# A change to a kernel

A Trainium2 kernel in raw Bass. Each change is traced through the code before it is run; then its result is given, and at the end why.

## The inputs

From the reference program:

~~~python
kernel_name = 'mk_gnn_preln_d1_gnn_r8_af5081'
_drawn_inputs = setup_inputs
def setup_inputs(seed: int=0):
    np.random.seed(seed)
    _w = jnp.asarray
    def _rec_inputs():
        import jax
        import jax.numpy as jnp
        _gk = jax.random.key(seed)
        x = -0.000202 + 1 * jax.random.normal(jax.random.fold_in(_gk, 1), (12500, 128), jnp.float32)
        src = jax.random.randint(jax.random.fold_in(_gk, 2), (200000,), 0, 12500, jnp.int32)
        dst = jax.random.randint(jax.random.fold_in(_gk, 3), (200000,), 0, 12500, jnp.int32)
        _o = jnp.argsort(dst, stable=True)
        src = src[_o]
        dst = dst[_o]
        return (x, src, dst)
    x, src, dst = _rec_inputs()
    def _L0_gnn_setup():
        import jax, jax.numpy as jnp
        import numpy as np
        N, E, F, H, L = (6250, 75000, 128, 128, 5)
        key = jax.random.key(seed)
        ks = jax.random.split(key, 16)
        s = 1.0 / np.sqrt(H)
        u = lambda k, shape: jax.random.uniform(k, shape, jnp.float32, -s, s)
        return {'x': jax.random.normal(ks[0], (N, F), jnp.float32), 'edge_index': jax.random.randint(ks[1], (2, E), 0, N, jnp.int64), 'enc_w1': u(ks[2], (H, F)), 'enc_b1': u(ks[3], (H,)), 'enc_w2': u(ks[4], (H, H)), 'enc_b2': u(ks[5], (H,)), 'conv_w': u(ks[6], (L, H, H)), 'gru_wih': u(ks[7], (3 * H, H)), 'gru_whh': u(ks[8], (3 * H, H)), 'gru_bih': u(ks[9], (3 * H,)), 'gru_bhh': u(ks[10], (3 * H,)), 'dec_w1': u(ks[11], (H, H)), 'dec_b1': u(ks[12], (H,)), 'dec_w2': u(ks[13], (F, H)), 'dec_b2': u(ks[14], (F,))}
    _L0_gnn_all = _L0_gnn_setup()
    _L0_gnn_in = {k: v for k, v in _L0_gnn_all.items() if k in ('enc_w1', 'enc_b1', 'enc_w2', 'enc_b2', 'conv_w', 'gru_wih', 'gru_whh', 'gru_bih', 'gru_bhh', 'dec_w1', 'dec_b1', 'dec_w2', 'dec_b2')}
    del _L0_gnn_all
    return {'x': x, 'src': src, 'dst': dst, 'L0_gnn_enc_w1': _L0_gnn_in['enc_w1'], 'L0_gnn_enc_b1': _L0_gnn_in['enc_b1'], 'L0_gnn_enc_w2': _L0_gnn_in['enc_w2'], 'L0_gnn_enc_b2': _L0_gnn_in['enc_b2'], 'L0_gnn_conv_w': _L0_gnn_in['conv_w'], 'L0_gnn_gru_wih': _L0_gnn_in['gru_wih'], 'L0_gnn_gru_whh': _L0_gnn_in['gru_whh'], 'L0_gnn_gru_bih': _L0_gnn_in['gru_bih'], 'L0_gnn_gru_bhh': _L0_gnn_in['gru_bhh'], 'L0_gnn_dec_w1': _L0_gnn_in['dec_w1'], 'L0_gnn_dec_b1': _L0_gnn_in['dec_b1'], 'L0_gnn_dec_w2': _L0_gnn_in['dec_w2'], 'L0_gnn_dec_b2': _L0_gnn_in['dec_b2']}
def setup_inputs(seed=0):
    import zlib
    import numpy as np
    out = dict(_drawn_inputs(seed))
    spreads = {}
    factors = {'L0_gnn_enc_w1': 3.444,
     'L0_gnn_enc_b1': 5.835,
     'L0_gnn_enc_w2': 3.867,
     'L0_gnn_enc_b2': 9.198,
     'L0_gnn_conv_w': 4.2,
     'L0_gnn_gru_wih': 2.715,
     'L0_gnn_gru_whh': 21.298,
     'L0_gnn_gru_bih': 200.0,
     'L0_gnn_gru_bhh': 200.0,
     'L0_gnn_dec_b1': 8.0,
     'L0_gnn_dec_b2': 4.985}
    for name, (base, spread) in spreads.items():
        noise = np.random.default_rng([zlib.crc32(name.encode()), seed]).standard_normal(out[name].shape)
        drawn = base * np.exp(spread * noise) if base else spread * noise
        out[name] = jnp.asarray(drawn.astype(out[name].dtype))
    for name, factor in factors.items():
        out[name] = (out[name] * factor).astype(out[name].dtype)
    return out
~~~

## The kernel

This version passes the check below. Parts that the changes do not touch are left out, as marked.

~~~python
from contextlib import ExitStack
import concourse.bass as bass
from concourse import mybir
P = 128
F32 = mybir.dt.float32
F32R = mybir.dt.float32r
BF16 = mybir.dt.bfloat16
FP16 = mybir.dt.float16
U8 = mybir.dt.uint8
U16 = mybir.dt.uint16
I16 = mybir.dt.int16
I32 = mybir.dt.int32
# ... lines 13 to 17 left out
LAYERS = 5
H = 128
EPS = 1e-5
X_PARTS = 4
CHUNK = 512
J = CHUNK // P
CHUNKS = -(-N_NODES // CHUNK)
LAST = CHUNKS - 1
LAST_J = -(-(N_NODES - LAST * CHUNK) // P)
NODES_PAD = LAST * CHUNK + LAST_J * P
BLOCKS = NODES_PAD // P
TILES = -(-N_EDGES // P)
GT = 8
GROUPS = -(-TILES // GT)
GROUP_NODES = NODES_PAD // GROUPS
TILE_NODES = GROUP_NODES // GT
MARGIN = 64
ROWS = P
# ... lines 36 to 38 left out
STEPS = CHUNK // GROUP_NODES
ITER_TILES = STEPS * GT
TAIL_GROUPS = GROUPS - LAST * STEPS
SLOTS = 4
TILE_COLS = CHUNKS * ITER_TILES
GROUP_COLS = CHUNKS * STEPS
SUM_COLS = CHUNK + MARGIN
DENSE_CHUNKS = 14
FIRST_DENSE = 10
PIECE = 7
PIECES = BLOCKS // PIECE
# ... lines 50 to 52 left out
PORTIONS = PIECES // 2
PORTION = 2 * PIECE
AHEAD, FRONT, LIGHT = 6, 12, 7
FIRST_BUILT, FIRST_STRIP, FIRST_PORTION = 6, 9, 0
SUB = 4
SUBS = DENSE_CHUNKS * CHUNK // SUB
SET = 4
SET_PAIRS = SET // 2
PAIR_NODES = 2 * SUB
CHUNK_PAIRS = CHUNK // PAIR_NODES
CHUNK_SETS = CHUNK_PAIRS // SET_PAIRS
ALL_PAIRS = DENSE_CHUNKS * CHUNK_PAIRS
SETS = DENSE_CHUNKS * CHUNK_SETS
EIGHTH = 64
EIGHTHS = CHUNK // EIGHTH
HALF = EIGHTH // 2
EIGHTH_PAIRS = EIGHTH // PAIR_NODES
ALL_EIGHTHS = DENSE_CHUNKS * EIGHTHS
ROW = PIECE * EIGHTH
# ... lines 72 to 90 stand in the diff
W_BLOCKS = 15
W_LATER = 7
B_ENC1, B_ENC2, B_IH, B_HH, B_DEC1 = 0, 1, 2, 5, 8
B_COLS = 9
R, Z, N = 0, 1, 2
# ... lines 96 to 100 left out
N_FLAGS = 5
def tiles_of(c, s):
    return min(GT, TILES - (c * STEPS + s) * GT) if isinstance(c, int) else GT
def in_turn(a, b):
# ... lines 105 to 107 left out
    return [(first, x) for _, first, x in sorted(both)]
def in_stages(*stages, between=None):
    for number in range(CHUNKS + len(stages) - 1):
# ... lines 111 to 119 left out
class Stage:
    def __init__(self, layer):
        self.layer = layer
        self.first = layer == 0
# ... lines 124 to 129 left out
        first, end = (self.c0 - 1, STEPS - 1), (LAST, TAIL_GROUPS - 1)
# ... lines 131 to 164 left out
        before = AHEAD if step < 0 else self.pieces_to(step - 1)
# ... lines 166 to 168 left out
    def spread_gru(self):
        ready = [(self.strip_end(i) + 2, i) for i in range(self.dense)]
        ready += [((d + 1) * STEPS + (2 if d < self.gathered_chunks - 1 else 1), self.dense + d) for d in range(self.gathered_chunks)]
        self.gru_at, at = {}, -3
        for step, chunk in sorted(ready) + [(self.steps, LAST)]:
            at = self.gru_at[chunk] = max(step, at + 3)
# ... lines 175 to 180 left out
    def gathered(self, c, s):
        if not isinstance(c, int):
            at = self.c0 + 1
# ... lines 184 to 190 left out
    def piece(self, i, p):
        if not self.first and isinstance(i, int) and i == 0:
# ... lines 193 to 198 left out
    def pieces_loaded(self, i, p):
        return (i + self.strips) * (16 * PIECES // 2) + 16 * (p // 2 + 1)
    def old_loaded(self, d, kind):
        return d * 16 + 16 * (self.old[kind] + 1)
def gnn(nc, x, src, dst, dst_next, firsts, group_firsts, dst_rows, windows, weights, biases, dec_b2, out):
    table = [nc.dram_tensor(f"table{i}", (NODES_PAD, 2 * H), F32, kind="Internal").ap() for i in range(2)]
# ... lines 205 to 211 stand in the diff
            return rows[0:LAST * CHUNK, :].rearrange("(c j p) f -> c p j f", p=P, j=J)[c, :, :, :]
        return rows[LAST * CHUNK:NODES_PAD, :].rearrange("(j p) f -> p j f", p=P)
    def by_tile(tile, j, f=H):
        return tile[:, 0:j * f].rearrange("p (j f) -> p j f", f=f)
    ctx = ExitStack()
    with ctx:
        def sb(name, shape, dt=F32):
            return ctx.enter_context(nc.sbuf_tensor(name, shape, dt))
        def ps(name):
            return ctx.enter_context(nc.psum_tensor(name, [P, CHUNK], F32))
        def sem(name):
            return ctx.enter_context(nc.semaphore(name))
        w = sb("w", [P, W_BLOCKS * H])
# ... lines 225 to 242 left out
        strip_sum = sb("strip_sum", [P, CHUNK])
        h_old = [sb("h_old0", [P, CHUNK]), sb("h_old1", [P, CHUNK])]
# ... lines 245 to 258 left out
        room = early_room.enter_context(nc.sbuf_tensor("room", [P, ROOM + HOT_ROOM], F32))
# ... lines 260 to 263 left out
        messages = sb("messages", [P, SLOTS, GT, 2, H], F32R)
        selection = sb("selection", [P, 2, GT, ROWS], F32R)
        taken = [0]
        def carve(elements, dt=F32, size=4):
            at = taken[0]
            taken[0] += (elements * size + 3) // 4
            assert taken[0] <= ROOM
            piece = room[:, at:taken[0]]
            return piece if dt is F32 else piece.bitcast(dt)
# ... lines 273 to 282 left out
        tile_f = carve(DENSE_CHUNKS)
        tile_i = carve(DENSE_CHUNKS, I32)
        start_f = carve(DENSE_CHUNKS)
        start_i = carve(DENSE_CHUNKS, I32)
        grain_i = carve(DENSE_CHUNKS, I32)
# ... lines 288 to 299 left out
        cols_i = carve(WINDOW, I32)
        group_firsts_i = carve(GROUP_COLS, I32)
        group_first = carve(GROUP_COLS)
# ... lines 303 to 311 stand in the diff
        eighth_words = BLOCKS * EIGHTH // 4
# ... lines 313 to 328 stand in the diff
        dst_next_all_room = carve(max(TILE_COLS, SUBS), I32)
        dst_next_all = dst_next_all_room[:, 0:TILE_COLS]
        t_key = dst_next_all_room[:, 0:SUBS].bitcast(F32)
        limits_i = carve(SUBS, I32)
        t_in = limits_i.bitcast(F32)
        dst_i_room = carve(max(TILE_COLS, SUBS), I32)
        dst_i = dst_i_room[:, 0:TILE_COLS]
        src_i = carve(TILE_COLS, I32)
        limits = carve(SUBS)
        base_f = limits[:, 0:TILE_COLS]
# ... lines 339 to 345 stand in the diff
        edges_of = edges.rearrange("p (k i e) -> p k i e", i=2, e=P)
        agg_ps = [ps("agg_ps0"), ps("agg_ps1")]
        placed_ps = [agg[:, PLACE:PLACE + WINDOW] for agg in agg_ps]
        cols_ps = [agg[:, PLACE + WINDOW:CHUNK] for agg in agg_ps]
        r_ps, z_ps = ps("r_ps"), ps("z_ps")
        four_ps = ctx.enter_context(nc.psum_tensor("four_ps", [P, 4 * CHUNK], F32))
        hn_ps, table_ps, dec_ps, strip_ps = (four_ps[:, i * CHUNK:(i + 1) * CHUNK] for i in range(4))
        tr_ps, enc1_ps, enc2_ps = r_ps, z_ps, hn_ps
        key_ps = [dec_ps, strip_ps]
        fold_ps = [agg_ps[1], strip_ps]
        count_banks = [hn_ps, table_ps, dec_ps]
# ... lines 357 to 359 left out
        fold_stored = sem("fold_stored")
# ... lines 361 to 373 left out
        keys_turned = sem("keys_turned")
# ... lines 375 to 377 left out
        keys_loaded = [sem("keys_loaded0"), sem("keys_loaded1")]
# ... lines 379 to 415 left out
        counts_out = sem("counts_out")
# ... lines 417 to 421 left out
        strip_out = sem("strip_out")
# ... lines 423 to 433 left out
        g_src = [sem(f"g_src{i}") for i in range(LAYERS)]
        g_gathered = [sem(f"g_gathered{i}") for i in range(LAYERS)]
        g_step = [sem(f"g_step{i}") for i in range(LAYERS)]
        g_product = [sem(f"g_product{i}") for i in range(LAYERS)]
        g_scattered = [sem(f"g_scattered{i}") for i in range(LAYERS)]
# ... lines 439 to 453 left out
        def _(sp):
            for to, of in ((dst_i, dst), (first_i, firsts), (group_firsts_i, group_firsts), (dst_next_all, dst_next)):
                sp.dma_start(to, of).then_inc(edges_loaded, 16)
# ... lines 457 to 479 left out
            sp.wait_ge(fold_out, LAYERS)
            sp.dma_start(folded.rearrange("l p e -> p l e"), fold_stage).then_inc(fold_stored, 16)
            sp.wait_ge(fold_stored, 16)
# ... lines 483 to 498 left out
            def load_old(c, j, buffer, last_use):
# ... lines 500 to 502 left out
                sp.dma_start(h_old[buffer][:, 0:j * P], states[c, :, 0:j * P]).then_inc(h_loaded[buffer], 16)
            def new_state(layer, v, n, c, j):
                if layer < LAYERS - 1:
# ... lines 506 to 508 left out
            def new_table(layer, v, n, c, j):
                if layer < LAYERS - 1:
                    store_table((layer + 1) % 2, v + CHUNKS, c, j)
                else:
                    store_out(n, c, j)
            def store_eighth(e):
                sp.wait_ge(counts_out, (e + 1) * EIGHTH_PAIRS)
                c, q = divmod(e, EIGHTHS)
# ... lines 517 to 524 stand in the diff
                    for u in range(2):
                        sp.wait_ge(counts_stored[u], 16 * (i + 1) * EIGHTHS // 2)
                sp.dma_start(raw[:, p % 2, :, :].rearrange("p q e -> p (q e)"), adjacency[i, :, k.piece(i, p), :]).then_inc(raw_loaded[p % 2], 16)
            def load_portion(layer, portion, stored):
# ... lines 529 to 534 left out
            def next_portion(k, portion):
                if k.layer < LAYERS - 1:
# ... lines 537 to 539 left out
            def next_portions(k, step):
                late = k.late_portion()
                for portion in range(PORTIONS - 1):
                    used = (k.dense - 1) * PIECES + 2 * portion + 2
# ... lines 544 to 547 left out
            def first_layer(k):
# ... lines 549 to 556 left out
                sp.wait_ge(keys_out, KEY_BANKS)
                sp.dma_start(keys, edge_keys).then_inc(keys_stored, 16)
# ... lines 559 to 648 left out
            def general():
                def one_chunk(layer, c, j):
# ... lines 651 to 654 left out
                    sp.dma_start(h_old[0][:, 0:j * P], states[c, :, 0:j * P]).then_inc(h_loaded[0], 16)
# ... lines 656 to 672 left out
        def _(pool):
# ... lines 674 to 677 left out
            const(nc.gpsimd.iota(limits_i, pattern=[[SUB, SUBS]], base=0, channel_multiplier=0))
            const(nc.gpsimd.iota(limit_i, pattern=[[CHUNK, DENSE_CHUNKS]], base=0, channel_multiplier=SUB))
# ... lines 680 to 682 left out
            const(nc.gpsimd.iota(h_old[0][:, 0:KEYS].bitcast(I32), pattern=[[1, KEYS]], base=1, channel_multiplier=0))
# ... lines 684 to 694 left out
            assert n_consts[0] == N_CONSTS
            pool.wait_ge(tiles_found, 1)
            for i in range(DENSE_CHUNKS):
# ... lines 698 to 703 stand in the diff
            def gather_half(k, c, half, steps):
                pool.wait_ge(src_staged, c * 2 + (k.half + half + 1))
                pool.sem_inc(turns[0], 1)
                for s in steps:
# ... lines 708 to 710 left out
                    for t in range(tiles_of(c, s)):
                        at = s * GT + t
                        nc.gpsimd.indirect_dma_start(
                            messages[:, slot, t, :, :].rearrange("p i f -> p (i f)").bitcast(F32), None, table[k.layer % 2],
                            bass.IndirectOffsetOnAxis(ap=src_stage[:, at:at + 1], axis=0)).then_inc(gathered[slot], 16)
# ... lines 716 to 725 left out
            def general():
                def one_tile(layer, t):
# ... lines 728 to 736 left out
                    nc.gpsimd.indirect_dma_start(sums, bass.IndirectOffsetOnAxis(ap=tile_index[:, 0:1], axis=0),
                                                 tile_sums, None, compute_op=ALU.add).then_inc(g_scattered[layer], 16)
# ... lines 739 to 747 left out
        def _(act):
            for to, of in ((src_i, src), (w[:, :], weights), (b[:, :], biases), (b2_row, dec_b2)):
                act.dma_start(to, of).then_inc(loaded, 16)
            for layer in range(LAYERS):
                act.wait_ge(fold_sum, layer + 1)
                nc.scalar.activation(fold_stage[:, layer, :], fold_ps[layer % 2][:, 0:3 * H], ACT.Copy).then_inc(fold_out, 1)
# ... lines 754 to 774 left out
            def first_table(c, j):
                act.wait_ge(table_sum, c + 1)
                wait(act, first_tables_stored[c % 2], c // 2 * 16)
                nc.scalar.activation(first_halves[c % 2][:, 0:j, 0, :], by_tile(table_ps, j), ACT.Copy).then_inc(table_hi, 1)
            in_stages(take_transposes, take_first, take_second, first_table)
# ... lines 780 to 798 stand in the diff
                act.wait_ge(gates_ps, 4 * v + 1)
                wait(act, gru, 5 * v)
                nc.scalar.activation(gate_r[:, 0:n], r_ps[:, 0:n], ACT.Sigmoid, bias=b_rz[:, R:R + 1]).then_inc(gates_rz, 1)
# ... lines 802 to 807 left out
            def make_table(v, j, rows=table_ps):
                act.wait_ge(table_sum, v + (CHUNKS + 1))
                act.wait_ge(table_stored, 16 * (v + CHUNKS))
                nc.scalar.activation(by_half[:, 0:j, 0, :], by_tile(rows, j), ACT.Copy).then_inc(table_hi, 1)
# ... lines 812 to 821 left out
                nc.scalar.activation(out_stage[:, 0:j * P], out_stage[:, 0:j * P], ACT.Sigmoid).then_inc(dec_sig, 1)
            def count_edges(q):
                eighth, j = divmod(q, EIGHTH_PAIRS)
# ... lines 825 to 832 stand in the diff
                act.wait_ge(raw_loaded[p % 2], k.pieces_loaded(i, p))
                if k.first:
                    wait(act, unit_used, unit - (len(UNITS) - 1))
                else:
                    wait(act, unit_used, unit - (RING_UNITS - 1))
                if k.layer == 1 and i == 0 and u == 0:
                    if p == 0:
                        act.wait_ge(unit_used, k.strips * STRIP_UNITS)
                    if p == 1:
                        act.wait_ge(hot, SETS)
                        for side in range(2):
                            act.wait_ge(counts_stored[side], 16 * ALL_EIGHTHS // 2)
                to = counts[:, 0 if k.first else p % 2, a:e, :].rearrange("p k (q d) -> p k q d", d=EIGHTH)
                nc.scalar.activation(to, raw[:, p % 2, :, a * EIGHTH:e * EIGHTH].rearrange("p q (k d) -> p k q d", d=EIGHTH),
                                     ACT.Copy).then_inc(expanded, 1)
            def expand(k, i, p):
                for u in range(len(UNITS)):
# ... lines 850 to 857 stand in the diff
                    gates(v, j)
                if t == 2:
                    candidate(v, j)
# ... lines 861 to 954 left out
        def _(dve):
            n_prep = [0]
            def done(instruction):
                n_prep[0] += 1
                instruction.then_inc(prep, 1)
                dve.wait_ge(prep, n_prep[0])
# ... lines 961 to 978 left out
            def stats_of(c, j):
                for t in range(j):
                    last = ops.bn_stats(stats[:, bass.ds(c * J + t, 1), :].rearrange("p a s -> p (a s)"),
# ... lines 982 to 996 left out
            ops.scalar_tensor_tensor(out=ln_b, in0=ln_a, scalar=0.25, in1=ln_b, op0=ALU.mult, op1=ALU.add).then_inc(ln_var, 1)
            dve.wait_ge(ln_std, 1)
            done(ops.reciprocal(rstd, ln_b))
            def normalize(c, j):
                wait(dve, transposed, c)
                for t in range(j):
                    at = c * J + t
                    one = bass.ds(at, 1)
                    last = ops.tensor_scalar(x_norm[:, t * H:(t + 1) * H], x_rows[:, bass.ds(at * H, H)],
                                             mean[:, one], rstd[:, one], ALU.subtract, ALU.mult)
                last.then_inc(normed, 1)
# ... lines 1008 to 1013 left out
            def edges_of_subs(number):
                if number == 0:
                    done(ops.tensor_copy(dst_f, dst_i))
                if number == 1:
                    dve.wait_ge(tile_dsts_loaded, 16 * DENSE_CHUNKS)
# ... lines 1019 to 1046 left out
                if number == 11:
                    dve.wait_ge(loaded, 16 * N_LOADS)
                    done(ops.tensor_copy(src_all[:, :], src_i))
                    done(ops.tensor_tensor(b_rz[:, :], b[:, B_IH:B_IH + 2], b[:, B_HH:B_HH + 2], ALU.add))
                if number == 12:
                    dve.wait_ge(windows_loaded, 16 * DENSE_CHUNKS)
                    done(ops.tensor_copy(by_sub(t_u), edges_of[:, :, 1, :]))
                if number == 13:
                    done(ops.tensor_tensor(by_sub(t_u), by_sub(t_u), along(limit, P), ALU.subtract))
                if number == 14:
                    done(ops.tensor_reduce(flags[:, 3:4], by_sub(t_u)[:, :, P - 1], AX_X, ALU.min))
                    done(ops.tensor_scalar(flags[:, 3:4], flags[:, 3:4], float(SUB), None, ALU.is_lt))
                if number == 15:
                    done(ops.tensor_scalar(t_in, t_u, 0.0, None, ALU.is_ge))
                if number == 16:
                    done(ops.scalar_tensor_tensor(out=t_in, in0=t_u, scalar=float(SUB), in1=t_in, op0=ALU.is_lt, op1=ALU.mult))
                if number == 17:
                    done(ops.tensor_scalar(by_sub(t_key.bitcast(I32)), edges_of[:, :, 0, :], 7, None, ALU.arith_shift_right))
# ... lines 1065 to 1078 stand in the diff
            dve.wait_ge(flags_sum, 1)
            ops.tensor_copy(n_outside[:, :], agg_ps[1][0:1, 0:1]).then_inc(n_ready, 1)
            def stage(k, c):
                wait(dve, selected, c * STEPS + k.group)
                ops.tensor_copy(dst_stage[:, :], dst_rel[:, bass.ds(c * ITER_TILES, ITER_TILES)]).then_inc(dst_staged, 1)
                dve.wait_ge(dst_staged, c + (k.iteration + 1))
            def select(k, c, s):
                wait(dve, placed, c * STEPS + (k.group + s - 1))
                n = tiles_of(c, s)
                at = s * GT
                ops.tensor_tensor(selection[:, s % 2, 0:n, :], on_each(cols_ps[s % 2].bitcast(BF16), n),
                                  along(dst_stage[:, at:at + n], ROWS), ALU.is_equal).then_inc(selected, 1)
# ... lines 1091 to 1097 left out
            def stage_src(c, half):
                n = SLOTS * GT
                at = half * n
                ops.tensor_copy(src_stage[:, at:at + n], src_all[:, bass.ds(c * ITER_TILES + at, n)]).then_inc(src_staged, 1)
            def combine(k, c, s):
# ... lines 1103 to 1106 left out
                ops.tensor_reduce(rows[:, :], agg_ps[s % 2][:, 0:2 * H].rearrange("p (i f) -> p f i", i=2), AX_X, ALU.add).then_inc(combined, 1)
                if (s + 1) % SLOTS == 0 and not (isinstance(c, int) and c == LAST):
                    stage_src(c + 1, s // SLOTS)
            def add(k, c, s, sum_used=None):
# ... lines 1111 to 1114 left out
                at = s * GROUP_NODES
                if s == 0:
# ... lines 1117 to 1119 left out
                    ops.tensor_tensor(chunk_sum[:, whole:CHUNK], running[:, whole:CHUNK], part[:, 0:MARGIN], ALU.add).then_inc(chunk_moved, 1)
                    ops.tensor_copy(chunk_sum[:, 0:whole], running[:, 0:whole]).then_inc(chunk_moved, 1)
                    dve.wait_ge(chunk_moved, c * 2 + 2 * k.move0)
                    ops.tensor_tensor(running[:, 0:MARGIN], running[:, CHUNK:SUM_COLS], part[:, MARGIN:OLD], ALU.add).then_inc(agg_added, 1)
                else:
                    cols = running[:, at - MARGIN:at + MARGIN]
                    ops.tensor_tensor(cols, cols, part[:, 0:OLD], ALU.add).then_inc(agg_added, 1)
                ops.tensor_copy(running[:, at + MARGIN:at + MARGIN + GROUP_NODES], part[:, OLD:WINDOW]).then_inc(agg_added, 1)
# ... lines 1128 to 1137 left out
            def add_second_dense(k, c):
# ... lines 1139 to 1141 left out
                ops.tensor_tensor(running[:, 0:MARGIN], running[:, 0:MARGIN], placed_ps[0][:, MARGIN:OLD], ALU.add).then_inc(agg_added, 1)
                ops.tensor_copy(running[:, MARGIN:MARGIN + GROUP_NODES], placed_ps[0][:, OLD:WINDOW]).then_inc(agg_added, 1)
            def before_candidate(v, j, hn=hn_ps, i_n=r_ps):
# ... lines 1145 to 1148 left out
                ops.scalar_tensor_tensor(out=pre_n[:, 0:n], in0=hn[:, 0:n], scalar=b[:, B_HH + N:B_HH + N + 1],
                                         in1=gate_r[:, 0:n], op0=ALU.add, op1=ALU.mult).then_inc(gru, 1)
                dve.wait_ge(gru, 5 * v + 1)
                dve.wait_ge(gates_ps, 4 * v + 4)
                ops.tensor_tensor(pre_n[:, 0:n], pre_n[:, 0:n], i_n[:, 0:n], ALU.add).then_inc(gru, 1)
            def after_candidate(layer, v, n, j, h):
# ... lines 1155 to 1161 left out
                ops.tensor_tensor(diff[:, 0:to], diff[:, 0:to], gate_z[:, 0:to], ALU.mult).then_inc(gru, 1)
# ... lines 1163 to 1166 left out
                else:
                    dve.wait_ge(state_stored, 16 * CHUNKS * LAYERS)
                    dve.wait_ge(table_sum, CHUNKS * LAYERS)
                    wait(dve, relu_ready, n)
                ops.tensor_tensor(h_new[:, 0:to], diff[:, 0:to], gate_n[:, 0:to], ALU.add).then_inc(gru, 1)
            def add_bias(n, j):
                dve.wait_ge(dec2_done, n + 1)
                dve.wait_ge(table_stored, 16 * CHUNKS * LAYERS)
                wait(dve, out_stored, 16 * n)
                ops.tensor_tensor(by_tile(out_stage, j), by_tile(dec_ps, j), on_each(b2_all[:, :], j), ALU.add).then_inc(dec_biased, 1)
            def add_x(n, j):
                dve.wait_ge(dec_sig, n + 1)
                dve.wait_ge(x_again, 16 * (n + 1))
                ops.tensor_tensor(out_stage[:, 0:j * P], out_stage[:, 0:j * P], x_stage[:, 0:j * P], ALU.add).then_inc(out_ready, 1)
            def one_hots(m):
                wait(dve, built, (m - HOTS + 1) * SET_PAIRS)
                c, at = m // CHUNK_SETS, m % CHUNK_SETS * SET
                if at == 0:
                    dve.wait_ge(keys_loaded[c % 2], 16 * (c // 2 + 1))
# ... lines 1186 to 1196 stand in the diff
            def first_layer(k):
                c0 = k.c0
                def gru_steps(step):
                    for chunk, t in k.active(step):
# ... lines 1201 to 1203 left out
                        if t == 3:
                            after_candidate(0, n, None, j, h_old[0])
# ... lines 1206 to 1209 left out
                dve.wait_ge(keys_out, KEY_BANKS)
                ops.tensor_copy(key_cols, h_old[0][:, 0:KEYS].bitcast(I32)).then_inc(key_cols_there, 1)
# ... lines 1212 to 1220 left out
                for step in range(k.steps):
                    c, s = c0 + step // STEPS, step % STEPS
                    a, e = min(SETS, k.sets_to(step - 1) + 1), min(SETS, k.sets_to(step) + 1)
                    at = cuts(e - a, 4)
# ... lines 1225 to 1290 left out
            def general():
                def one_tile(layer, t):
# ... lines 1293 to 1299 left out
                    ops.tensor_scalar(tile_diag, identity[:, :], tile_dst, None, ALU.mult).then_inc(g_step[layer], 1)
                    dve.wait_ge(g_product[layer], 2 * t + 1)
                    ops.tensor_scalar(tile_equal, agg_ps[0][:, 0:P], tile_dst, None, ALU.is_equal).then_inc(g_step[layer], 1)
                    dve.wait_ge(g_gathered[layer], 16 * (t + 1))
                    ops.tensor_tensor(tile_messages, tile_halves[:, 0:H], tile_halves[:, H:2 * H], ALU.add).then_inc(g_step[layer], 1)
                    dve.wait_ge(g_step[layer], g + 4)
                    ops.tensor_tensor(tile_before, tile_equal, lower, ALU.mult).then_inc(g_step[layer], 1)
                    dve.wait_ge(g_step[layer], g + 5)
                    ops.tensor_reduce(tile_dup, tile_before, AX_X, ALU.add).then_inc(g_step[layer], 1)
# ... lines 1309 to 1312 left out
                    ops.tensor_tensor(tile_row, tile_row, tile_dup, ALU.mult).then_inc(g_step[layer], 1)
                    dve.wait_ge(g_step[layer], g + 9)
                    ops.tensor_tensor(tile_index, tile_row, tile_dst, ALU.add).then_inc(g_step[layer], 1)
# ... lines 1316 to 1341 left out
        def _(pe):
            mm = nc.tensor.matmul
            pe.wait_ge(loaded, 16 * N_LOADS)
            for layer in range(LAYERS):
                wait(pe, fold_out, layer - 1)
                mm(fold_ps[layer % 2][:, 0:3 * H], wblock(W_CONV[layer]), w[:, W_FOLD * H:(W_FOLD + 3) * H], start=True, stop=True).then_inc(fold_sum, 1)
            pe.wait_ge(consts, N_CONSTS)
            for i in range(FIRST_COLS):
                pe.wait_ge(hot_limits, i + 1)
                for d in range(DENSE_CHUNKS):
                    last = mm(agg_ps[0][:, d:d + 1], before_limit[i % 2][:, d * P:(d + 1) * P], ones_bf[:, :],
                              start=(i == 0 and d == 0), stop=(i == FIRST_COLS - 1 and d == DENSE_CHUNKS - 1), skip_group_check=True)
                last.then_inc(limit_sum, 1)
            mm(dec_ps[:, 0:H], ones_all[0:1, :], b2_row, start=True, stop=True).then_inc(b2_sum, 1)
            def rows_of(target, lhs, weight, j):
                for t in range(j):
                    last = mm(target[:, t * H:(t + 1) * H], lhs[:, t * P:(t + 1) * P], weight, start=True, stop=True)
                return last
            def turned_of(target, of, j):
                for t in range(j):
                    last = nc.tensor.transpose(target[:, t * H:(t + 1) * H], of[:, t * P:(t + 1) * P], identity[:, :])
                return last
            def transposes(c, j):
                pe.wait_ge(normed, c + 1)
                wait(pe, xT_ready, c)
                for t in range(j):
                    last = nc.tensor.transpose(tr_ps[:, t * P:(t + 1) * P], x_norm[:, t * H:(t + 1) * H], identity[:, :])
                last.then_inc(transposed, 1)
            def first_product(c, j):
# ... lines 1371 to 1373 left out
                mm(enc1_ps[:, 0:n], wblock(W_ENC1), xT[:, 0:n], start=True, stop=True).then_inc(enc1_done, 1)
            def second_product(c, j):
# ... lines 1376 to 1378 left out
                mm(enc2_ps[:, 0:n], wblock(W_ENC2), encT[:, 0:n], start=True, stop=True).then_inc(enc2_done, 1)
# ... lines 1380 to 1384 left out
            pe.wait_ge(keys_made, 1)
            for i in range(N_FLAGS):
                last = mm(agg_ps[1][0:1, 0:1], flags[:, i:i + 1], ones_all[:, 0:1], start=(i == 0), stop=(i == N_FLAGS - 1))
# ... lines 1388 to 1397 stand in the diff
                g = c * STEPS + (k.group + s)
                slot = s % SLOTS
                n_tiles = tiles_of(c, s)
# ... lines 1401 to 1403 left out
                for t in range(n_tiles):
                    last = mm(agg_ps[s % 2][:, 0:2 * H], selection[:, s % 2, t, :], messages[:, slot, t, :, :].rearrange("p i f -> p (i f)"),
                              start=(t == 0), stop=(t == n_tiles - 1), skip_group_check=True)
                last.then_inc(summed, 1)
            def place_group(k, c, s):
                pe.wait_ge(combined, c * STEPS + (k.group + s + 1))
                mm(placed_ps[s % 2], rows[:, :], place[:, :], start=True, stop=True, skip_group_check=True).then_inc(placed, 1)
            def gates(v, j, a, complete, h, h_ready):
# ... lines 1412 to 1420 left out
                for gate, bank in ((R, r_ps), (Z, z_ps)):
                    mm(bank[:, 0:n], wblock(W_FOLD + gate), a[:, 0:n], start=False, stop=True).then_inc(gates_ps, 1)
                mm(hn_ps[:, 0:n], wblock(W_HH + N), h[:, 0:n], start=True, stop=True).then_inc(gates_ps, 1)
            def gate_n_input(v, j, a):
                n = j * P
                pe.wait_ge(gates_rz, 2 * v + 1)
                mm(r_ps[:, 0:n], wblock(W_FOLD + N), a[:, 0:n], start=True, stop=True).then_inc(gates_ps, 1)
            def early_gates(v, j, a, complete, h, h_ready):
# ... lines 1429 to 1438 left out
                for gate, bank in ((R, r_ps), (Z, z_ps)):
                    mm(bank[:, 0:n], wblock(W_FOLD + gate), a[:, 0:n], start=False, stop=True).then_inc(gates_ps, 1)
            def early_candidate(v, j, a, h):
                n = j * P
                pe.wait_ge(gates_rz, 2 * v + 1)
                mm(r_ps[:, 0:n], wblock(W_HH + N), h[:, 0:n], start=True, stop=True).then_inc(gates_ps, 1)
                pe.wait_ge(gates_rz, 2 * v + 2)
                mm(z_ps[:, 0:n], wblock(W_FOLD + N), a[:, 0:n], start=True, stop=True).then_inc(gates_ps, 1)
# ... lines 1447 to 1450 left out
            def decode_first(n, j):
                pe.wait_ge(relu_ready, n + 1)
                wait(pe, decT_ready, n)
                mm(table_ps[:, 0:j * P], wblock(W_DEC1), relu_h[:, 0:j * P], start=True, stop=True).then_inc(dec1_done, 1)
# ... lines 1455 to 1458 left out
            def build_counts(m):
                pe.wait_ge(hot, m + 1)
                for t in range(SET):
# ... lines 1462 to 1469 stand in the diff
                a, e = UNITS[u]
                if i == 0 and p % 2 == 0 and u == 0:
                    pe.wait_ge(parts_loaded[k.piece(i, p) // 2], 16 * (k.layer + 1))
                if p == 0 and u == 0:
                    wait(pe, strip_out, i + k.strips)
                pe.wait_ge(expanded, k.unit(i, p, u) + 1)
                for at in range(a, e):
                    block = k.piece(i, p) * PIECE + at
                    for half in range(2):
                        last = mm(strip_ps, parts[:, block, half, :], counts[:, 0 if k.first else p % 2, at, :],
                                  start=(p == 0 and at == 0 and half == 0), stop=(p == PIECES - 1 and at == PIECE - 1 and half == 1))
                last.then_inc(unit_used, 1)
# ... lines 1482 to 1584 left out
            def general():
# ... lines 1586 to 1590 left out
                def one_chunk(layer, c, j):
# ... lines 1592 to 1594 left out
                    for t in range(j):
                        last = nc.tensor.transpose(agg_ps[0][:, t * P:(t + 1) * P], sum_rows[:, t * H:(t + 1) * H], identity[:, :])
# ... lines 1597 to 1614 left out
HOT_ROOM = SET * KEYS // 2 + SET * P // 2
ROOM = (BLOCKS * 2 * H + 2 * PIECE * CHUNK + 2 * PIECE * CHUNK // 4 + SLOTS * GT * 2 * H + 2 * GT * ROWS)
def kernel(x, src, dst, L0_gnn_enc_w1, L0_gnn_enc_b1, L0_gnn_enc_w2, L0_gnn_enc_b2, L0_gnn_conv_w, L0_gnn_gru_wih,
# ... lines 1618 to 1627 left out
    edges = TILE_COLS * P
# ... lines 1629 to 1658 left out
~~~

## The check

Each version is built for the chip and then run in the instruction-level simulator with its race detector on. The run must end, and the outputs must be finite and agree with the reference within bounds. A version can fail by a data race, a semaphore race, a deadlock, NaN or inf, wrong values, a read of memory that it has not written, or a refusal by the build. The simulator fills memory that was never written with NaN and refuses most reads of bytes that still belong to an earlier tile.

## Change 1, to the kernel above

~~~diff
--- before.py
+++ after.py
@@ -72,19 +72,20 @@
 COUNT_BANKS = 3
 G_LAST = 7
 HOTS = 2
-KEYS = BLOCKS * SUB
+KEYS = BLOCKS * SUB // 2
 KEY_SETS = CHUNK // SUB
 GRAIN = 16
 WIN_ROWS = N_EDGES // GRAIN + 8
 FIRST_COLS = -(-TILE_COLS // P)
-KEY_BANKS = -(-2 * DENSE_CHUNKS * P // CHUNK)
+KEY_TILES = 3 * DENSE_CHUNKS
+KEY_BANKS = -(-KEY_TILES // J)
 def cuts(n, parts):
     return [(n * i + parts - 1) // parts for i in range(parts + 1)]
 X_AT = cuts(LAST, X_PARTS)
 assert GROUP_NODES * GROUPS == NODES_PAD and GROUPS % SLOTS == 0 and STEPS == 2 * SLOTS and TAIL_GROUPS == SLOTS
 assert PLACE + WINDOW + ROWS // 2 <= CHUNK
 assert MARGIN <= GROUP_NODES and TILE_NODES * GT == GROUP_NODES and FIRST_DENSE < DENSE_CHUNKS
-assert PIECE * PIECES == BLOCKS and PIECES % 2 == 0 and KEYS <= CHUNK and KEYS < 2048
+assert PIECE * PIECES == BLOCKS and PIECES % 2 == 0 and 2 * KEYS <= CHUNK and KEYS < 2048 and 2 * DENSE_CHUNKS % J == 0
 assert LAST % (2 * X_PARTS) == 0 and ALL_EIGHTHS % 2 == 0 and SET == 4
 W_FOLD, W_HH, W_ENC1, W_ENC2, W_DEC1, W_DEC2 = 0, 3, 7, 8, 10, 11
 W_CONV = (9, 6, 12, 13, 14)
@@ -205,7 +206,7 @@
     folded = nc.dram_tensor("folded", (LAYERS, P, 3 * H), F32, kind="Internal").ap()
     states = nc.dram_tensor("states", (CHUNKS, P, CHUNK), F32, kind="Internal").ap()
     adjacency = nc.dram_tensor("adjacency", (DENSE_CHUNKS, P, PIECES, EIGHTHS * ROW), U8, kind="Internal").ap()
-    keys = nc.dram_tensor("keys", (P, 2 * SUBS), F32, kind="Internal").ap()
+    keys = nc.dram_tensor("keys", (P, 3 * SUBS), F32, kind="Internal").ap()
     sums = nc.dram_tensor("sums", (NODES_PAD + DUMP_ROWS, H), F32, kind="Internal").ap()
     def chunk_rows(rows, c, j):
         if j == J:
@@ -303,9 +304,8 @@
         place_i = carve(GROUP_COLS, I32)
         assert taken[0] <= BUILD_ROOM
         taken[0] = BUILD_ROOM
-        edge_keys = carve(2 * SUBS)
+        edge_keys = carve(3 * SUBS)
         first_stages = [table_stage[:, :], carve(J * 2 * H)]
-        fold_stage = carve(LAYERS * 3 * H).rearrange("p (l e) -> p l e", l=LAYERS)
         assert taken[0] <= BLOCKS * 2 * H
         taken[0] = BLOCKS * 2 * H
         second = taken[0] + PIECE * CHUNK
@@ -313,16 +313,16 @@
         eighth_counts = room[:, second:second + 2 * eighth_words].bitcast(U16).rearrange("p (u k d) -> p u k d", u=2, d=HALF)
         eighth_rows = room[:, second:second + 2 * eighth_words].bitcast(U8).rearrange("p (u n e) -> p u n e", u=2, n=PIECES)
         keys_at = second + 2 * eighth_words
-        chunk_keys = [room[:, keys_at:keys_at + 2 * KEY_SETS], h_old[1][:, 0:2 * KEY_SETS]]
-        assert keys_at + 2 * KEY_SETS <= second + PIECE * CHUNK
+        chunk_keys = [room[:, keys_at:keys_at + 3 * KEY_SETS], h_old[1][:, 0:3 * KEY_SETS]]
+        assert keys_at + 3 * KEY_SETS <= second + PIECE * CHUNK
         hot_words, low_words = SET * KEYS // 2, SET * P // 2
         w_later = w[:, W_LATER * H:W_BLOCKS * H]
         key_rooms = [room[:, ROOM:ROOM + hot_words], w_later[:, 0:hot_words]]
-        low_rooms = [room[:, ROOM + hot_words:ROOM + HOT_ROOM], h_old[1][:, 2 * KEY_SETS:2 * KEY_SETS + low_words]]
+        low_rooms = [room[:, ROOM + hot_words:ROOM + HOT_ROOM], w_later[:, hot_words:hot_words + low_words]]
         key_hot = [r.bitcast(BF16).rearrange("p (t k) -> p t k", t=SET) for r in key_rooms]
         low_hot = [r.bitcast(BF16).rearrange("p (t k) -> p t k", t=SET) for r in low_rooms]
-        key_cols = w_later[:, hot_words:hot_words + KEYS // 2].bitcast(FP16)
-        assert hot_words + KEYS // 2 <= (W_BLOCKS - W_LATER) * H and 2 * KEY_SETS + low_words <= CHUNK
+        key_cols = w_later[:, hot_words + low_words:hot_words + low_words + KEYS // 2].bitcast(FP16)
+        assert hot_words + low_words + KEYS // 2 <= (W_BLOCKS - W_LATER) * H and 3 * KEY_SETS <= CHUNK
         base_i_room = carve(max(TILE_COLS, SUBS), I32)
         base_i = base_i_room[:, 0:TILE_COLS]
         t_low = base_i_room[:, 0:SUBS].bitcast(F32)
@@ -339,7 +339,9 @@
         before_limit = [carve(SUBS, BF16, 2) for _ in range(2)]
         tile_dsts = carve(SUBS, I32)
         edges = carve(2 * SUBS, I32)
+        fold_stage = edges[:, 0:LAYERS * 3 * H].bitcast(F32).rearrange("p (l e) -> p l e", l=LAYERS)
         t_u = dst_i_room[:, 0:SUBS].bitcast(F32)
+        t_high, t_weight = limits, t_in
         def by_sub(values):
             return values.rearrange("p (k e) -> p k e", e=P)
         first_halves = [stage.bitcast(F32R).rearrange("p (j i f) -> p j i f", i=2, f=H) for stage in first_stages]
@@ -517,8 +519,8 @@
                 sp.dma_start(adjacency[c, :, :, q * ROW:(q + 1) * ROW], eighth_rows[:, e % 2, :, :]).then_inc(counts_stored[e % 2], 16)
             def load_keys(c):
                 wait(sp, hot, (c - 1) * CHUNK_SETS)
-                sp.dma_start(chunk_keys[c % 2].rearrange("p (i s) -> p i s", i=2),
-                             keys.rearrange("p (i c s) -> c p i s", i=2, s=KEY_SETS)[c, :, :, :]).then_inc(keys_loaded[c % 2], 16)
+                sp.dma_start(chunk_keys[c % 2].rearrange("p (i s) -> p i s", i=3),
+                             keys.rearrange("p (i c s) -> c p i s", i=3, s=KEY_SETS)[c, :, :, :]).then_inc(keys_loaded[c % 2], 16)
             def load_piece(k, i, p):
                 wait(sp, expanded, (i + k.strips) * STRIP_UNITS + (p - 2) * len(UNITS) + len(UNITS))
                 if k.first and p == 0:
@@ -698,6 +700,7 @@
                 nc.gpsimd.indirect_dma_start(tile_dsts[:, i * P:(i + 1) * P], None, dst_rows,
                                              bass.IndirectOffsetOnAxis(ap=tile_i[:, i:i + 1], axis=0)).then_inc(tile_dsts_loaded, 16)
             pool.wait_ge(windows_found, 1)
+            pool.wait_ge(fold_stored, 16)
             for i in range(DENSE_CHUNKS):
                 nc.gpsimd.indirect_dma_start(edges[:, i * 2 * P:(i + 1) * 2 * P], None, windows,
                                              bass.IndirectOffsetOnAxis(ap=grain_i[:, i:i + 1], axis=0)).then_inc(windows_loaded, 16)
@@ -780,19 +783,13 @@
             for i in range(KEY_BANKS):
                 act.wait_ge(keys_turned, i + 1)
                 first = i * CHUNK
-                n_keys = max(0, min(CHUNK, SUBS - first))
-                n_all = min(CHUNK, 2 * SUBS - first)
-                banked = key_ps[i % 2].rearrange("p (e s j) -> p e j s", s=2, j=EIGHTH_PAIRS)
-                each = 2 * EIGHTH_PAIRS
-                if n_keys:
-                    last = nc.scalar.activation(edge_keys[:, first:first + n_keys].rearrange("p (e j s) -> p e j s", s=2, j=EIGHTH_PAIRS),
-                                                banked[:, 0:n_keys // each, :, :], ACT.Copy)
-                if n_all > n_keys:
-                    lows = edge_keys[:, first + n_keys:first + n_all].bitcast(BF16).rearrange("p (e j s f) -> p e j s f", s=2, j=EIGHTH_PAIRS, f=2)
-                    n = (n_all - n_keys) // each
-                    for side in range(2):
-                        of = banked[:, n_keys // each:n_all // each, :, side:side + 1]
-                        last = nc.scalar.activation(lows[:, :, :, side, :], of.broadcast_to([P, n, EIGHTH_PAIRS, 2]), ACT.Copy)
+                n = min(CHUNK, 3 * SUBS - first)
+                if first < 2 * SUBS:
+                    last = nc.scalar.activation(edge_keys[:, first:first + n], key_ps[i % 2][:, 0:n], ACT.Copy)
+                else:
+                    lows = edge_keys[:, first:first + n].bitcast(BF16).rearrange("p (s f) -> p s f", f=2)
+                    of = key_ps[i % 2][:, 0:n].rearrange("p (s f) -> p s f", f=1)
+                    last = nc.scalar.activation(lows, of.broadcast_to([P, n, 2]), ACT.Copy)
                 last.then_inc(keys_out, 1)
             def gates(v, j):
                 n = j * P
@@ -825,8 +822,8 @@
                 if j == 0:
                     wait(act, counts_stored[eighth % 2], 16 * (eighth // 2))
                 act.wait_ge(built, q + 1)
-                nc.scalar.activation(eighth_counts[:, eighth % 2, :, j * SUB:(j + 1) * SUB],
-                                     count_banks[q % COUNT_BANKS][:, 0:KEYS].rearrange("p (k d) -> p k d", d=SUB), ACT.Copy).then_inc(counts_out, 1)
+                nc.scalar.activation(eighth_counts[:, eighth % 2, :, j * SUB:(j + 1) * SUB].rearrange("p k (s d) -> p k s d", s=2),
+                                     count_banks[q % COUNT_BANKS][:, 0:2 * KEYS].rearrange("p (s k d) -> p k s d", s=2, d=SUB // 2), ACT.Copy).then_inc(counts_out, 1)
             def expand_unit(k, i, p, u):
                 a, e = UNITS[u]
                 unit = k.unit(i, p, u)
@@ -850,8 +847,7 @@
                     expand_unit(k, i, p, u)
             def strip_done(k, i):
                 act.wait_ge(unit_used, (i + k.strips + 1) * STRIP_UNITS)
-                nc.scalar.activation(strip_sum[:, :].rearrange("p (q s d) -> p q d s", s=2, d=HALF),
-                                     strip_ps[:, :].rearrange("p (q d s) -> p q d s", s=2, d=HALF), ACT.Copy).then_inc(strip_out, 1)
+                nc.scalar.activation(strip_sum[:, :], strip_ps[:, :], ACT.Copy).then_inc(strip_out, 1)
             def chunk_step(layer, t, v, n, j):
                 last_layer = layer == LAYERS - 1
                 if t == 1:
@@ -1065,14 +1061,20 @@
                 if number == 18:
                     done(ops.tensor_copy(t_low, t_key.bitcast(I32)))
                 if number == 19:
-                    done(ops.scalar_tensor_tensor(out=t_key, in0=t_low, scalar=float(SUB), in1=t_u, op0=ALU.mult, op1=ALU.add))
+                    done(ops.tensor_scalar(t_high, t_u, float(SUB // 2), None, ALU.is_ge))
                 if number == 20:
+                    done(ops.scalar_tensor_tensor(out=t_key, in0=t_low, scalar=float(SUB // 2), in1=t_high, op0=ALU.mult, op1=ALU.add))
+                if number == 21:
                     done(ops.scalar_tensor_tensor(out=t_key, in0=t_key, scalar=1.0, in1=t_in, op0=ALU.add, op1=ALU.mult))
-                if number == 21:
+                if number == 22:
+                    done(ops.scalar_tensor_tensor(out=t_weight, in0=t_high, scalar=-float(SUB // 2), in1=t_u, op0=ALU.mult, op1=ALU.add))
+                if number == 23:
+                    done(ops.tensor_scalar(t_weight, t_weight, 255.0, 1.0, ALU.mult, ALU.add))
+                if number == 24:
                     done(ops.tensor_scalar(by_sub(t_u.bitcast(I32)), edges_of[:, :, 0, :], P - 1, None, ALU.bitwise_and))
-                if number == 22:
+                if number == 25:
                     done(ops.tensor_scalar(t_low, t_u.bitcast(I32), 1.0, None, ALU.add))
-                if number == 23:
+                if number == 26:
                     dve.wait_ge(b2_sum, 1)
                     ops.tensor_copy(b2_all[:, :], dec_ps[:, 0:H]).then_inc(keys_made, 1)
             in_stages(normalize, None, None, first_low_halves, between=edges_of_subs)
@@ -1186,11 +1188,9 @@
                 of = chunk_keys[c % 2]
                 for t in range(SET):
                     key = of[:, at + t:at + t + 1]
-                    if t % 2 == 0:
-                        ops.tensor_scalar(key_hot[m % HOTS][:, t, :], key_cols, key, None, ALU.is_equal)
-                    else:
-                        ops.tensor_scalar(key_hot[m % HOTS][:, t, :], key_cols, key, 256.0, ALU.is_equal, ALU.mult)
-                pairs = of[:, KEY_SETS + at:KEY_SETS + at + SET].bitcast(BF16).rearrange("p (t o f) -> p t o f", o=1, f=2)
+                    weight = of[:, KEY_SETS + at + t:KEY_SETS + at + t + 1]
+                    ops.tensor_scalar(key_hot[m % HOTS][:, t, :], key_cols, key, weight, ALU.is_equal, ALU.mult)
+                pairs = of[:, 2 * KEY_SETS + at:2 * KEY_SETS + at + SET].bitcast(BF16).rearrange("p (t o f) -> p t o f", o=1, f=2)
                 columns = key_cols[:, 0:P].rearrange("p (t o f) -> p t o f", t=1, f=2)
                 ops.tensor_tensor(low_hot[m % HOTS].rearrange("p t (o f) -> p t o f", f=2), columns.broadcast_to([P, SET, P // 2, 2]),
                                   pairs.broadcast_to([P, SET, P // 2, 2]), ALU.is_equal).then_inc(hot, 1)
@@ -1388,10 +1388,9 @@
             last.then_inc(flags_sum, 1)
             for i in range(KEY_BANKS):
                 wait(pe, keys_out, i - 1)
-                for t in range(min(J, 2 * DENSE_CHUNKS - i * J)):
-                    at = i * J + t
-                    of = t_key if at < DENSE_CHUNKS else t_low
-                    at %= DENSE_CHUNKS
+                for t in range(min(J, KEY_TILES - i * J)):
+                    of = (t_key, t_weight, t_low)[(i * J + t) // DENSE_CHUNKS]
+                    at = (i * J + t) % DENSE_CHUNKS
                     last = nc.tensor.transpose(key_ps[i % 2][:, t * P:(t + 1) * P], of[:, at * P:(at + 1) * P], identity[:, :])
                 last.then_inc(keys_turned, 1)
             def sum_group(k, c, s):
@@ -1462,8 +1461,8 @@
                     q = m * SET_PAIRS + t // 2
                     if t % 2 == 0:
                         wait(pe, counts_out, q - (COUNT_BANKS - 1))
-                    last = mm(count_banks[q % COUNT_BANKS][:, 0:KEYS], low_hot[m % HOTS][:, t, :], key_hot[m % HOTS][:, t, :],
-                              start=(t % 2 == 0), stop=(t % 2 == 1))
+                    last = mm(count_banks[q % COUNT_BANKS][:, t % 2 * KEYS:(t % 2 + 1) * KEYS], low_hot[m % HOTS][:, t, :], key_hot[m % HOTS][:, t, :],
+                              start=True, stop=True, skip_group_check=True)
                     if t % 2 == 1:
                         last.then_inc(built, 1)
             def sum_unit(k, i, p, u):
~~~

### Trace

1. Inventory, in diff order.
- `KEYS` 392→196; `KEY_TILES`=42; `KEY_BANKS` 7→11; asserts.
- DRAM `keys` becomes (P, 5376).
- `edge_keys` 5376 words; `fold_stage` leaves the carve.
- `chunk_keys` 384 words; `low_rooms[1]` and `key_cols` move inside `w_later`.
- `fold_stage` aliases `edges`; `t_high`=`limits`, `t_weight`=`t_in`.
- `load_keys` takes i=3.
- Pool waits `fold_stored`.
- ACT key evacuation, `count_edges` view, `strip_done` plain copy.
- DVE steps 19 to 26; `one_hots` weight.
- PE key transposes in three parts; `build_counts` uses two column halves.

2. Constants. NODES_PAD=24*512+256=12544, BLOCKS=98, SUBS=14*128=1792, TILE_COLS=25*64=1600. KEYS=196 and 2*KEYS=392≤512. 2*DENSE_CHUNKS=28 divides by 4. KEY_BANKS=ceil(42/4)=11. All printed asserts with known values hold.

3. Room. BUILD_ROOM is left out. The carve after it was 3584+1024+1920=6528 words and is now 5376+1024=6400, so the `taken[0] <= BLOCKS * 2 * H` assert holds if it held before. `keys_at` is second+3136, and 3136+384=3520≤3584. In `w_later`, 392+256+98=746≤1024. `HOT_ROOM`=392+256=648, which is exactly what `key_rooms[0]` and `low_rooms[0]` take. SBUF use shrinks.

4. Is `edge_keys` growth a hazard? Its last third covers the words that held `first_stages[1]`, which now sits where `fold_stage` was. Both names are carved disjointly. Later portion loads may land over `edge_keys`; SP issues `sp.dma_start(keys, edge_keys).then_inc(keys_stored, 16)`, and the wait before those loads is left out. The whole used range still starts at the same word and ends earlier. Nothing printed shows an early load over it.

5. `fold_stage` in `edges`: 1920≤3584 words, bitcast F32, so the shape is good. ACT writes it after `fold_sum`, SP stores it after `fold_out` reaches LAYERS, and `fold_stored` rises by 16 on completion. Pool would overwrite it with the windows gather, and `pool.wait_ge(fold_stored, 16)` stands in front. The Trainium skill's DMA page says the full increment of 16 means that all the data has landed, so the source reads are over too.

6. Can that new wait close a cycle? Pool's window gathers feed DVE step 12. The fold chain needs only `loaded`, PE's first matmuls, ACT's first activations and SP reaching its fold wait. SP's lines 457 to 479 are left out; those printed just before them are loads, and nothing printed on the chain depends on `windows_loaded`. No cycle is shown.

7. DVE arithmetic for u=dst-limit.
- Step 18 leaves block in `t_low`; step 19 gives high=(u≥2).
- Step 20: key=2*block+high. Step 21: (key+1)*in, so 1..196, or 0 outside.
- Step 22: u-2*high. Step 23: 1+255*that, giving 1, 256, 1, 256 for u=0..3.
- Steps 24 and 25: src&127, then +1.

Step 21 reads `t_in` before step 22 overwrites it, and step 22 reads `t_u` before step 24 overwrites it. Each step ends with `done`, which waits on `prep`. Outside the sub, the weight can be some millions in size but is finite, and `key_cols` starts at 1, so the product is zero.

8. Is `limits` still alive at step 19? It holds limits and `base_f`, whose uses lie in hidden lines 1019-1046 at numbers up to 10, and `dst_rel` is what `stage` reads. The `along(limit, P)` operand is another tensor. Number 26 must also be reached: the loop is `range(CHUNKS + len(stages) - 1)`=28 trips, 0..27. How `between` is called is left out, but the loop's range includes 26.

9. Key transposes. i=0: tiles 0..3 of `t_key`; i=3: tiles 12, 13 of `t_key` and 0, 1 of `t_weight`; i=6: tiles 24..27, the end of `t_weight`; i=7: `t_low`; i=10: two tiles, 256 columns. ACT: for i=6, first=3072<3584, plain copy; for i=7, first=3584, the bf16 duplicate; for i=10, n=min(512,256)=256. The boundary falls between banks. `[P,n,1]` broadcasts to `[P,n,2]`, matching lows. Bank reuse is guarded by `wait(pe, keys_out, i - 1)`. Bank 0 is `dec_ps`; b2's copy out of it increments `keys_made`, which PE waits for.

10. Is `t_weight` overwritten while PE reads it? By the printed carves it starts at word 28672, under `eighth_counts`. ACT writes counts only after `built`, which needs `hot`, `keys_loaded` and a load of the keys derived from all banks. The data chain runs through `dve.wait_ge(keys_out, KEY_BANKS)`, so the reads are finished.

11. `load_keys`: "(i c s)" with i=3, s=128 leaves c=14; destination [P,3,128]. c=2 waits `hot`≥32, when chunk 0's sets are consumed. `h_old[1]` 0:384 no longer meets `low_rooms[1]`, which is gone from it.

12. `w_later`: block 7 on. `low_hot[1]` is columns 392..648, formerly inside `key_hot[1]`, with the same readers (PE) and the same guard `wait(dve, built, (m - HOTS + 1) * SET_PAIRS)`. `key_cols` 648..746 lies mostly in block 12, a conv weight used by the fold matmuls. The tensor-engine page of the Trainium skill says MATMULs complete in program order, so `keys_out` at 11 follows them. Its later overwriting lies in the same span the old `key_hot[1]` had.

13. `one_hots`: key and weight are both fp32 [P,1] pointer scalars, satisfying the same-dtype rule. For at=124, t=3 the weight column is 128+127=255, and the low columns are 380..384. `bitcast(BF16)` gives 8 elements, t=4, f=2. `key_cols[:, 0:P]` holds 1..128, within 196.

14. `build_counts`: t=0 writes columns 0:196, t=1 writes 196:392, both with start. Does the second start harm the first? The PSUM page says that `first_mm` clears bits and not data, and nothing accumulates afterwards. `built` is on the second matmul, so both halves are in. Bank reuse: `wait(pe, counts_out, q - 2)` at t even covers both.

15. Layout. Subs come in natural order now: pair j of an eighth is subs 2j, 2j+1. ACT's input "(s k d)" becomes [P,98,2,2]; output columns 4j+2s+d as u16 are bytes 8j+4s+2d+odd, which is node 4s+2*high+odd of that pair. Low byte weight 1, high byte weight 256: agrees. Thus 64 bytes stand in node order, `expand_unit` keeps q then d, and the old permutation in `strip_done` is rightly gone. Each removed activation carried `strip_out` or `keys_out`, both still incremented.

16. Weighing. Shapes, byte order, waits and aliases close in the printed lines. The riskiest access is the gather into `edges` over `fold_stage`, closed by `pool.wait_ge(fold_stored, 16)`. Residual doubt lies in left-out lines: early portion loads over the longer `edge_keys`, and the hidden users of `limits`. The forecast is a pass.

Verdict before the run: it passes the check (chance of passing: 83 in 100).

### Result

The version passed the check. It also gave the right result on a Trainium2 chip.

## Why change 1 passed

A near version failed with a data race:

~~~text
RaceCondition: Single-core race (core 0)
WRITE(messages) without proper synchronization with prior op READ(room) which is PE instruction #455, but this WRITE is only synchronized with PE instructions through #439. The current op is SDMA packets on SWDGE queue 0 (qPoolDynamic) engines 0,1,2,3,4,5,6,7,8,9,10,11,12,13,14,15 (#36 on engine 0).
Prior Instruction I-29007 :  PE Matmult out=[dt.float32@four_ps_set+1920:[[2048, 128], [1, 128]]] in=[dt.float32@identity_set:[[128, 128], [1, 128]], dt.float32@room_set+33984:[[44936, 128], [1, 128]]] start_tensor_calc=True stop_tensor_calc=True is_transpose=True tile_size=(128, 128) tile_position=(0, 0)  update:S[keys_turned]++1
[cut]
~~~

From that version to this one:

~~~diff
--- before.py
+++ after.py
@@ -342,5 +342,5 @@
         fold_stage = edges[:, 0:LAYERS * 3 * H].bitcast(F32).rearrange("p (l e) -> p l e", l=LAYERS)
         t_u = dst_i_room[:, 0:SUBS].bitcast(F32)
-        t_weight = limits
+        t_high, t_weight = limits, t_in
         def by_sub(values):
             return values.rearrange("p (k e) -> p k e", e=P)
@@ -1062,11 +1062,11 @@
                     done(ops.tensor_copy(t_low, t_key.bitcast(I32)))
                 if number == 19:
-                    done(ops.tensor_scalar(t_weight, t_u, float(SUB // 2), None, ALU.is_ge))
+                    done(ops.tensor_scalar(t_high, t_u, float(SUB // 2), None, ALU.is_ge))
                 if number == 20:
-                    done(ops.scalar_tensor_tensor(out=t_key, in0=t_low, scalar=float(SUB // 2), in1=t_weight, op0=ALU.mult, op1=ALU.add))
+                    done(ops.scalar_tensor_tensor(out=t_key, in0=t_low, scalar=float(SUB // 2), in1=t_high, op0=ALU.mult, op1=ALU.add))
                 if number == 21:
                     done(ops.scalar_tensor_tensor(out=t_key, in0=t_key, scalar=1.0, in1=t_in, op0=ALU.add, op1=ALU.mult))
                 if number == 22:
-                    done(ops.scalar_tensor_tensor(out=t_weight, in0=t_weight, scalar=-float(SUB // 2), in1=t_u, op0=ALU.mult, op1=ALU.add))
+                    done(ops.scalar_tensor_tensor(out=t_weight, in0=t_high, scalar=-float(SUB // 2), in1=t_u, op0=ALU.mult, op1=ALU.add))
                 if number == 23:
                     done(ops.tensor_scalar(t_weight, t_weight, 255.0, 1.0, ALU.mult, ALU.add))
~~~

The easiest break is the home of the new transpose source. PE reads `t_weight` after `keys_made`, while Pool may already be gathering into `messages`, whose memory overlaps the freed `room`.

Summing the printed carves from 25088 puts `limits_i` (hence `t_in`) at words 28672 to 30464 and `limits` at 33856 to 35648. Taking the terms of `ROOM` in order, `messages` begins at 25088+7168+1792=34048. That placement is inferred, since the allocation lines between are left out, but the message fits it.

In the near version `t_weight = limits`. The blamed transpose reads `room_set+33984`, which is 33856+128, tile 1 of `limits`, into `four_ps_set+1920`, the last quarter of `strip_ps`. That is bank i=3, t=3, the 16th transpose. Its 128 words cross 34048. PE #455 minus 16 is #439, so the gather was likely ordered only behind the last flags matmul.

Here `t_high, t_weight = limits, t_in` keeps in `limits` a value that only DVE reads, last at number 22, before `keys_made` and the flags matmuls. The three PE sources, `t_key`, `t_weight` and `t_low`, all end at or below 30464. The rule comes from the message: a write needs an order after the prior read of the same bytes. The chip gave the right result for this version; the near version on a chip is not run.

The trace in hindsight. The forecast was right. Step 10 came nearest: it placed `t_weight` at 28672 and ordered the count writes after PE's reads, but it never asked about `messages`, the overlap that broke the near version. Step 16 therefore named the gather into `edges` as riskiest instead. Step 12 is false in "lies mostly in block 12": columns 648..746 lie wholly within that block's 640..768. Step 15 is false in "Each removed activation carried `strip_out` or `keys_out`": the replaced activation in `count_edges` carried `counts_out`, which its replacement still increments, and of the old key activations only the last in each bank carried `keys_out`. Steps 4, 6 and 8 rested partly on left-out lines: loads over `edge_keys`, a wait cycle, and hidden users of `limits`. The passing run settles these for this version.

To carry over. When a change gives another engine a new read of scratch whose memory is later reused, compute the word range and check it against every later owner, including tensors allocated over the freed space, and find the wait that orders that owner after the new read.
